# Graph network layer: edge sums per node, MLP and layer normalisation

A Trainium2 kernel in raw Bass, and a series of changes to it. Each change is traced through the code, then its result is given.

The kernel sums edge features per node by source and by destination and feeds the sums, together with `x`, through a small MLP with normalisation. Its main loop walks 98 chunks of up to 2,048 edges: 27 SHARING pairs, 7 node groups of three SUMMING pairs, and one PLAIN pair. The scalar and vector engines split the fp32 features into three bf16 parts in `parts`, the vector engine builds one-hot and equality matrices, and the tensor engine spreads node numbers into the PSUM tile `ps_nodes` and multiplies those matrices with the features into `ps_pay`, `ps_win` and `ps_share`. Buffers indexed by `b` alternate from chunk to chunk. Counted semaphores alone order the engines; some start above zero, for example `s_quad` at 5, which is why chunk `c` is complete at `QUADS * c + 9`.

## The inputs

The reference program's inputs, by name, type and shape:

~~~text
x: float32 [6250, 64]
src: int32 [200000]
dst: int32 [200000]
edge_attr_64: float32 [200000, 64]
L0_gnn_W1: float32 [192, 256]
L0_gnn_b1: float32 [256]
L0_gnn_W2: float32 [256, 64]
L0_gnn_b2: float32 [64]
~~~

## The kernel

This version passes the check below. Parts that the changes do not touch are left out, as marked.

~~~python
from contextlib import ExitStack
import concourse.bass as bass
from concourse import mybir
from concourse.alu_op_type import AluOpType as ALU
N_NODES = 6250
N_EDGES = 200000
D = 64
D_HID = 256
P = 128
EPS = 1e-05
COLS = 16
QUAD = 4
QUADS = COLS // QUAD
CHUNK = P * COLS
N_CHUNKS = -(-N_EDGES // CHUNK)
LAST_EDGES = N_EDGES - (N_CHUNKS - 1) * CHUNK
LAST_PARTS = LAST_EDGES // COLS
PAD = CHUNK - LAST_EDGES
PAIRS = N_CHUNKS // 2
assert N_CHUNKS % 2 == 0 and LAST_EDGES % COLS == 0 and PAD <= LAST_EDGES
OUT_TABLES = 4
TABLE_ROWS = 6400
SPARE = N_NODES
ZERO_TIMES = 5
assert TABLE_ROWS >= N_NODES + P and TABLE_ROWS % P == 0
NT = N_NODES // P
N_TILES = NT + 1
REST = N_NODES - NT * P
GT = 4
assert NT % (2 * GT) == 0
SHARE = 5
SHARE_FROM = COLS - SHARE
GROUP_BLOCKS = 7
GROUP_NODES = GROUP_BLOCKS * P
NODE_GROUPS = -(-N_NODES // GROUP_NODES)
UNITS = 6
SHARE_CHUNKS = N_CHUNKS - 2 - NODE_GROUPS * UNITS
SHARE_PAIRS = SHARE_CHUNKS // 2
UNIT_TILES = SHARE_CHUNKS // UNITS
SLOT_W = 3 * D + 2
OH_BUFS = 3
assert SHARE_CHUNKS % 2 == 0 and SHARE_CHUNKS % UNITS == 0 and UNIT_TILES % OH_BUFS == 0
assert NODE_GROUPS * GROUP_NODES <= TABLE_ROWS
ALL_TABLES = OUT_TABLES + 1
POW = 60
def build(nc, x, src, dst, edges, w1, b1, w2, b2, consts, out):
    fp32 = mybir.dt.float32
    bf16 = mybir.dt.bfloat16
    i32 = mybir.dt.int32
    ACT = mybir.ActivationFunctionType
    AX = mybir.AxisListType
    fp16 = mybir.dt.float16
    out_tab = nc.dram_tensor("out_tables", (ALL_TABLES * TABLE_ROWS, D), fp32, kind="Internal").ap()
    slot_tab = nc.dram_tensor("slot_tiles", (NODE_GROUPS, P, SHARE_CHUNKS * SLOT_W), bf16, kind="Internal").ap()
    in_tab = nc.dram_tensor("in_table", (TABLE_ROWS, D), fp32, kind="Internal").ap()
    with ExitStack() as ctx:
        def sb(name, shape, dt=fp32):
            return ctx.enter_context(nc.sbuf_tensor(name, shape, dt))
        def ps(name, shape):
            return ctx.enter_context(nc.psum_tensor(name, shape, fp32))
        def sem(name):
            return ctx.enter_context(nc.semaphore(name))
# ... lines 63 to 71 left out
        group_slot = cst[:, 3 * P + 4 + GROUP_NODES + NODE_GROUPS:3 * P + 4 + GROUP_NODES + 2 * NODE_GROUPS]
        iota_h = sb("iota_h", [P, GROUP_NODES], fp16)
        above_bf = sb("above_bf", [P, P], bf16)
        nothing = sb("nothing", [P, 6 * D], bf16)
        ones_bf = sb("ones_bf", [P, P], bf16)
        slot = sb("slot", [P, SHARE_CHUNKS, SHARE])
        share_nodes = sb("share_nodes", [P, SHARE_CHUNKS, SHARE, 2], bf16)
        fullest = sb("fullest", [P, 1])
# ... lines 80 to 110 left out
        with ExitStack() as early:
            def sb_early(name, shape, dt=fp32):
                return early.enter_context(nc.sbuf_tensor(name, shape, dt))
# ... lines 114 to 122 left out
        with ExitStack() as middle:
            def sb_middle(name, shape, dt=fp32):
                return middle.enter_context(nc.sbuf_tensor(name, shape, dt))
# ... lines 126 to 131 left out
        with ExitStack() as late:
            def sb_late(name, shape, dt=fp32):
                return late.enter_context(nc.sbuf_tensor(name, shape, dt))
# ... lines 135 to 150 left out
        ps_winT = bank[3][0:D, 0:P]
        ps_share = bank[4:8]
        s_cst = sem("s_cst")
        s_row = [sem(f"s_row{n}") for n in range(2)]
# ... lines 155 to 166 left out
        s_hi_rows = sem("s_hi_rows")
        s_feat = [sem(f"s_feat{b}") for b in range(2)]
        s_hi = sem("s_hi")
        s_rest = sem("s_rest")
        s_mid = sem("s_mid")
        s_lo = sem("s_lo")
        s_nodes = sem("s_nodes")
        s_same = sem("s_same")
        s_hot = sem("s_hot")
        s_rel = sem("s_rel")
        s_pay = sem("s_pay")
        s_quad = sem("s_quad")
        s_ev = sem("s_ev")
        s_wsum = sem("s_wsum")
        s_wT = sem("s_wT")
        s_wadd = sem("s_wadd")
        s_rep = sem("s_rep")
        s_tgt = sem("s_tgt")
        s_free = sem("s_free")
        s_tab = [sem(f"s_tab{k}") for k in range(OUT_TABLES)]
        s_in = sem("s_in")
        s_inl = sem("s_inl")
        s_in_ready = sem("s_in_ready")
        s_inT = sem("s_inT")
        s_ranks = sem("s_ranks")
        s_nodes_in = sem("s_nodes_in")
        s_to_slot = sem("s_to_slot")
        s_slot = sem("s_slot")
        s_slot_ev = sem("s_slot_ev")
        s_slot_out = [sem(f"s_slot_out{b}") for b in range(2)]
        s_slot_in = [sem(f"s_slot_in{b}") for b in range(2)]
        s_slot_rel = sem("s_slot_rel")
        s_to_node = sem("s_to_node")
        s_tile = sem("s_tile")
        s_sums = sem("s_sums")
        s_flush = sem("s_flush")
        s_share_out = sem("s_share_out")
        s_tail = sem("s_tail")
        s_ina = sem("s_ina")
        s_agg = sem("s_agg")
        GROUPS = NT // GT
        x_out = [sb(f"x_out{b}", [P, GT, 2 * D]) for b in range(2)]
        stats = sb("stats", [P, GT, 6])
        mv = sb("mv", [P, GT, 2])
        var_eps = sb("var_eps", [P, GT])
        minus_half = sb("minus_half", [P, GT])
        in_now = sb("in_now", [P, D])
# ... lines 214 to 230 left out
        PRE_FLAG = 24
        W_LOADS = 5
        block = ctx.enter_context(nc.Block())
        class Mode:
            def __init__(self, n, cols=COLS, window=False, share=False, sums=False, only=0):
                self.n, self.cols, self.window, self.share, self.sums, self.only = n, cols, window, share, sums, only
                self.quads = [(QUAD * q, min(QUAD, cols - QUAD * q)) for q in range(-(-cols // QUAD))]
        SHARING = Mode(0, SHARE_FROM, window=True, share=True)
        SUMMING = Mode(0, window=True, sums=True)
        PLAIN = Mode(0, window=True)
        BY_DST = Mode(1)
        SHARE_BY_SRC = Mode(0, only=SHARE_FROM)
        SHARE_QUADS = len(SHARING.quads)
        assert SHARE_QUADS % 2 == 1
        def quad_no(c, mode):
            return SHARE_QUADS * c if mode is SHARING else QUADS * c - (QUADS - SHARE_QUADS) * SHARE_CHUNKS
        def quad_buf(q, b, mode):
            return (b + q) % 2 if mode is SHARING else q % 2
        def main_loop(e, pair, before_group=None, after_group=None):
            with e.Fori(0, SHARE_PAIRS) as i:
                pair(i, SHARING, None)
            with e.Fori(0, NODE_GROUPS) as g:
                if before_group:
                    before_group(g)
                with e.Fori(0, UNITS // 2) as k:
                    pair(g * (UNITS // 2) + k + SHARE_PAIRS, SUMMING, (g, k))
                if after_group:
                    after_group(g)
            pair(PAIRS - 1, PLAIN, None)
        row_view = [v[0:(N_CHUNKS - 1) * CHUNK].rearrange("(c k) -> c k", k=CHUNK) for v in (src, dst)]
        ROUNDS = -(-NODE_GROUPS // 2)
        PRE_RANKS = 19
        def unit_tiles(q):
            return range(UNIT_TILES * q // QUADS, UNIT_TILES * (q + 1) // QUADS)
        TB = 5
        TBATCH = [(n, a, min(a + TB, COLS)) for n in range(2) for a in range(0, COLS, TB)]
        BATCHES = len(TBATCH) // 2
        def tiles_of(t, g, lead=0):
            if isinstance(g, int) and g == GROUPS:
                return t[lead + NT * P:lead + (NT + 1) * P, :]
            return t[bass.ds(g * (GT * P) + lead, GT * P), :].rearrange("(p t) d -> p (t d)", t=GT)
        def tiles_in(g):
            return 1 if isinstance(g, int) and g == GROUPS else GT
        def tile_cols(t, g, n):
            return t[:, bass.ds(g * GT, n), :]
        def all_groups(e, group):
            with e.Fori(0, GROUPS // 2 - 1) as j:
                for b in range(2):
                    group(j, 2 * j + b, b)
            for g in range(GROUPS - 2, GROUPS + 1):
                group(g // 2, g, g % 2)
        @block.sync
        def _(e):
# ... lines 284 to 291 left out
            def load_chunks(pair, first_chunk, last_pair):
                for b in range(2):
                    c = first_chunk + b
                    e.wait_ge(s_rest, c + 1)
                    if last_pair and b == 1:
                        e.wait_ge(s_pad, 1 if first_chunk == N_CHUNKS - 2 else 2)
                        e.dma_start(feat[b][0:LAST_PARTS, :, :],
                                    edges[(N_CHUNKS - 1) * CHUNK:N_EDGES, :].rearrange(
# ... lines 300 to 305 left out
            def load_pair(i, mode, at):
# ... lines 307 to 313 left out
                for b in range(2):
                    u = UNITS * g + 2 * k + b
                    e.wait_ge(s_tile, UNIT_TILES * (u + 1) + 1)
                    e.dma_start(slots_in[b][:, :, :].rearrange("p t w -> p (t w)"),
                                slot_tab[bass.ds(g, 1), :, bass.ds((2 * k + b) * (UNIT_TILES * SLOT_W), UNIT_TILES * SLOT_W)
# ... lines 319 to 327 left out
            with e.If(again > 0):
# ... lines 329 to 333 left out
                with e.Fori(0, N_TILES) as i:
                    e.wait_ge(s_ina, i + 1)
                    e.dma_start(in_now[:, :], in_tab[bass.ds(i * P, P), :]).then_inc(s_inl, 16)
            def load_group(g, b):
                n = tiles_in(g)
                for k in range(ALL_TABLES):
                    e.dma_start(tabs[b][:, k, 0:n * D], tiles_of(out_tab, g, k * TABLE_ROWS)).then_inc(s_load[b], 16)
            def group(j, g, b):
                if not isinstance(g, int) or g + 2 <= GROUPS:
                    e.wait_ge(s_sum, g + 1)
                    load_group(g + 2, b)
                e.wait_ge(s_ln, g + 1)
                if isinstance(g, int) and g == GROUPS:
                    e.dma_start(out[NT * P:N_NODES, :], xs[0:REST, NT, :]).then_inc(s_out, 16)
                else:
                    e.dma_start(tiles_of(out, g), tile_cols(xs, g, GT).rearrange("p r d -> p (r d)")).then_inc(s_out, 16)
# ... lines 350 to 357 left out
        def _(e):
# ... lines 359 to 362 left out
            def clear(table, s):
                e.dma_start(table.rearrange("(p t r) d -> p t (r d)", p=P, t=ZERO_TIMES),
                            zeros[:, :, :].to_broadcast([P, ZERO_TIMES, zeros.shape[2]])).then_inc(s, 16)
# ... lines 366 to 368 left out
            def uses(k, cols):
                return len(range(k, cols, OUT_TABLES))
# ... lines 371 to 394 left out
            def add_pair(i, mode, at):
                for b in range(2):
                    add_chunk(2 * i + b, b, mode)
            main_loop(e, add_pair)
            for k in range(OUT_TABLES):
                e.wait_ge(s_tab[k], 16 * (uses(k, COLS) * (N_CHUNKS - SHARE_CHUNKS) + uses(k, SHARE_FROM) * SHARE_CHUNKS + 1))
            e.wait_ge(s_pre, PRE_FLAG)
            again = e.value_load(flag_i[0:1, 0:1], min_val=0, max_val=1)
            with e.If(again > 0):
# ... lines 404 to 406 left out
                with e.Fori(2 * PAIRS, 2 * PAIRS + SHARE_PAIRS) as i:
                    add_pair(i, SHARE_BY_SRC, None)
                e.wait_ge(s_in, 16 * (COLS * (N_CHUNKS + SHARE_CHUNKS) + 1))
                e.sem_inc(s_ina, 1)
            e.sem_inc(s_agg, 1)
            def group(j, g, b):
                e.wait_ge(s_ag, g + 1)
                e.nop(nofuse=True)
                e.tensor_tensor(rstd[:, 0:tiles_in(g)], var_eps[:, 0:tiles_in(g)], minus_half[:, 0:tiles_in(g)],
                                ALU.pow).then_inc(s_rs, 1)
            all_groups(e, group)
        @block.scalar
        def _(e):
# ... lines 420 to 443 left out
            def split_hi(i, c, b):
                e.wait_ge(s_feat[b], 16 * (i + 1))
                e.wait_ge(s_quad, QUADS * c + 1)
                e.activation(parts[b][:, :, 1:1 + D], feat[b][:, :, :], ACT.Copy).then_inc(s_hi, 1)
            def split_mid(c, b):
                e.wait_ge(s_rest, c + 3)
                e.activation(parts[b][:, :, 1 + D:1 + 2 * D], rest[b][:, :, :], ACT.Copy).then_inc(s_mid, 1)
            def chunk(i, c, b, mode, ahead):
                if ahead:
                    split_hi(i + b, c + 1, 1 - b)
                if mode.share:
                    e.activation(parts[b][:, SHARE_FROM:COLS, 1 + 3 * D:1 + SLOT_W],
                                 share_nodes[:, bass.ds(c, 1), :, :].rearrange("p a k w -> p (a k) w"),
                                 ACT.Copy).then_inc(s_nodes_in, 1)
                e.wait_ge(s_free, c + 1)
                for q, (t, n) in enumerate(mode.quads):
                    e.wait_ge(s_pay, quad_no(c, mode) + q + 1)
                    quad = ps_pay[:, 0:n * (D + 1)].rearrange("p (t d) -> p t d", d=D + 1)
                    e.activation(payload[b][:, t:t + n, :], quad[:, :, 1:D + 1], ACT.Copy)
                    e.activation(weights[b][:, t:t + n], quad[:, :, 0], ACT.Copy).then_inc(s_ev, 1)
                    if ahead and q == 0:
                        split_mid(c + 1, 1 - b)
                if mode.share:
                    e.wait_ge(s_slot_out[b], 16 * (i + 1))
                    for r in range(ROUNDS):
                        e.wait_ge(s_slot, ROUNDS * c + r + 1)
                        n = min(2, NODE_GROUPS - 2 * r)
                        e.activation(slots_out[b][:, 2 * r:2 * r + n, :],
                                     ps_share[r % 2][:, 0:n * SLOT_W].rearrange("p (g w) -> p g w", w=SLOT_W),
                                     ACT.Copy).then_inc(s_slot_ev, 1)
                    e.wait_ge(s_slot_ev, ROUNDS * c + ROUNDS + 2)
                    e.dma_start(slot_tab[:, :, bass.ds(c * SLOT_W, SLOT_W)].rearrange("g p w -> p g w"),
                                slots_out[b][:, :, :]).then_inc(s_slot_out[b], 16)
            def chunk_pair(i, mode, at):
                for b in range(2):
                    chunk(i, 2 * i + b, b, mode, mode is not PLAIN or b == 0)
            def store_group(g):
                e.wait_ge(s_flush, g + 2)
                e.dma_start(out_tab[bass.ds(g * GROUP_NODES + OUT_TABLES * TABLE_ROWS, GROUP_NODES), :].rearrange(
                    "(a p) d -> p a d", p=P), group_sum[:, :, :]).then_inc(s_share_out, 16)
            def prologue(pair):
                split_hi(pair, 2 * pair, 0)
                split_mid(2 * pair, 0)
# ... lines 487 to 504 left out
            def out_of_transposes(g, b):
                n = tiles_in(g) * P
                e.wait_ge(s_nt, g + 1)
                e.activation(aggT[D:2 * D, bass.ds(g * (GT * P), n)], bank[b][D:2 * D, 0:n], ACT.Copy)
                e.activation(xT[b][:, 0:n], bank[b][0:D, 0:n], ACT.Copy).then_inc(s_cat, 1)
            def group(j, g, b):
                n = tiles_in(g) * P
                e.wait_ge(s_o, g + 1)
                for m in range(2):
                    e.wait_ge(s_h, 2 * g + m + 1)
                    e.activation(hid[:, m, 0:n], bank[4 + m][:, 0:n], ACT.Relu,
                                 bias=b1s[:, m:m + 1]).then_inc(s_relu, 1)
                if not isinstance(g, int) or g < GROUPS:
                    out_of_transposes(g + 1, 1 - b)
# ... lines 519 to 522 left out
        def _(e):
            steps = [0]
            def step(ins):
                steps[0] += 1
                ins.then_inc(s_pre, 1)
                e.wait_ge(s_pre, steps[0])
# ... lines 529 to 564 left out
            e.wait_ge(s_one, 6)
            share = cols_f[0][:, 0:SHARE_CHUNKS, SHARE_FROM:COLS]
            whole = [P, SHARE_CHUNKS * SHARE]
            step(e.tensor_copy(node_i[:, :, :], share))
            step(e.tensor_scalar(node_hi_i[:, :, :], node_i[:, :, :], 0x1F80, None, ALU.bitwise_and))
            e.tensor_copy(share_nodes[:, :, :, 0], node_hi_i[:, :, :])
            e.tensor_tensor(share_nodes[:, :, :, 1], node_i[:, :, :], node_hi_i[:, :, :], ALU.subtract)
            for k in range(SHARE):
                last = e.tensor_tensor(
                    from_group[:, :, k, :],
                    cols_f[0][:, 0:SHARE_CHUNKS, SHARE_FROM + k:SHARE_FROM + k + 1].to_broadcast(
                        [P, SHARE_CHUNKS, NODE_GROUPS + 1]),
                    group_first.rearrange("p (a g) -> p a g", a=1).to_broadcast([P, SHARE_CHUNKS, NODE_GROUPS + 1]),
                    ALU.is_ge)
            step(last)
            step(e.tensor_tensor(in_group[:, :, :, :].rearrange("p c k g -> p (c k) g"),
                                 from_group[:, :, :, 0:NODE_GROUPS].rearrange("p c k g -> p (c k) g"),
                                 from_group[:, :, :, 1:].rearrange("p c k g -> p (c k) g"), ALU.subtract))
            for k in range(SHARE):
                step(e.tensor_tensor(before[:, :, k + 1, :], before[:, :, k, :], in_group[:, :, k, :], ALU.add))
            e.wait_ge(s_ranks, 1)
            ranks = bank[6][:, 0:SHARE_CHUNKS * NODE_GROUPS].rearrange("p (c g) -> p c g", g=NODE_GROUPS)
            step(e.tensor_tensor(first_slot[:, :, :], ranks, group_slot.rearrange("p (a g) -> p a g", a=1).to_broadcast(
                [P, SHARE_CHUNKS, NODE_GROUPS]), ALU.add))
            step(e.tensor_reduce(fullest[:, :], bank[7][:, 0:SHARE_CHUNKS * NODE_GROUPS], AX.X, ALU.max))
            step(e.tensor_scalar(fullest[:, :], fullest[:, :], P + 0.5, None, ALU.is_gt))
            step(e.tensor_tensor(shift[:, :], shift[:, :], fullest[:, :], ALU.max))
            step(e.tensor_copy(flag_i[:, :], shift[:, :]))
            assert steps[0] == PRE_FLAG, steps
            step(e.tensor_scalar(shift[:, :], shift[:, :], float(1 << 14), None, ALU.mult))
            for k in range(SHARE):
                last = e.tensor_tensor(place[:, :, k, :], before[:, :, k, :], first_slot[:, :, :], ALU.add)
            step(last)
            step(e.tensor_tensor(place[:, :, :, :].rearrange("p c k g -> p (c k g)"),
                                 place[:, :, :, :].rearrange("p c k g -> p (c k g)"),
                                 in_group[:, :, :, :].rearrange("p c k g -> p (c k g)"), ALU.mult))
            step(e.tensor_reduce(slot[:, :, :].rearrange("p c k -> p (c k)"),
                                 place[:, :, :, :].rearrange("p c k g -> p (c k) g"), AX.X, ALU.add))
            step(e.tensor_scalar(slot[:, :, :], slot[:, :, :], shift[:, 0:1], None, ALU.subtract))
            step(e.tensor_scalar(off_base[:, :], base[:, :], shift[:, 0:1], None, ALU.subtract))
            e.wait_ge(s_te, 2 * BATCHES)
            e.wait_ge(s_one, 6)
            def split_rest(c, b):
                e.wait_ge(s_hi, c + 1)
                e.tensor_tensor(rest[b][:, :, :], feat[b][:, :, :], parts[b][:, :, 1:1 + D],
                                ALU.subtract).then_inc(s_rest, 1)
            def split_lo(c, b):
                e.wait_ge(s_mid, c + 1)
                e.tensor_tensor(parts[b][:, :, 1 + 2 * D:1 + 3 * D], rest[b][:, :, :],
                                parts[b][:, :, 1 + D:1 + 2 * D], ALU.subtract).then_inc(s_lo, 1)
            def add_window(c, b, d):
                at = e.value_load(win_at[0:1, bass.ds(d, 1)], min_val=0, max_val=N_NODES)
                e.wait_ge(s_wT, c + 1)
                e.wait_ge(s_wadd, c + 2)
                e.tensor_tensor(aggT[0:D, bass.ds(at, P)], aggT[0:D, bass.ds(at, P)], ps_winT,
                                ALU.add).then_inc(s_wadd, 1)
            def tiles_to_nodes(u, b, tiles):
                for i in tiles:
                    e.wait_ge(s_tile, UNIT_TILES * u + i + 2 - OH_BUFS + 2 * UNIT_TILES)
                    e.nop(nofuse=True)
                    e.tensor_scalar(to_node[i % OH_BUFS][:, :], iota_h[:, :], slot_rel[b][:, i:i + 1], None,
                                    ALU.is_equal).then_inc(s_to_node, 1)
            def chunk(c, b, d, mode, ahead, group, u):
                if mode.window:
                    e.wait_ge(s_quad, QUADS * c + 1)
                    e.tensor_scalar(rel[b][:, :], cols_f[1][:, bass.ds(d, 1), :].rearrange("p a j -> p (a j)"),
                                    off_base[:, bass.ds(d, 1)], None, ALU.subtract).then_inc(s_rel, 1)
                for q in range(QUADS):
                    e.wait_ge(s_quad, QUADS * c + q + 4)
                    if q < len(mode.quads):
                        t, n = mode.quads[q]
                        e.wait_ge(s_nodes, quad_no(c, mode) + q + 1)
                        own = cols_f[mode.n][:, bass.ds(d, 1), t:t + n].rearrange(
                            "p a (j k) -> p (a j) k", k=1).to_broadcast([P, n, P])
                        e.tensor_tensor(same[quad_buf(q, b, mode)][:, 0:n, :],
                                        ps_nodes[:, 0:n * P].rearrange("p (j k) -> p j k", k=P),
                                        own, ALU.is_equal).then_inc(s_same, 1)
                    if mode.window:
                        if q == 0:
                            e.wait_ge(s_rel, c + 1)
                        for j in range(QUAD):
                            hot = e.tensor_scalar(onehot[q % 2][:, j, :], iota_bf[:, :],
                                                  rel[b][:, QUAD * q + j:QUAD * q + j + 1], None, ALU.is_equal)
                        hot.then_inc(s_hot, 1)
                    if mode.share and q < 3:
                        for k in range(2 * q, min(2 * q + 2, SHARE)):
                            last = e.tensor_scalar(to_slot[b][:, k, :], iota_h[:, :],
                                                   slot[:, bass.ds(c, 1), k:k + 1].rearrange("p a k -> p (a k)"),
                                                   None, ALU.is_equal)
                        if q == 2:
                            last.then_inc(s_to_slot, 1)
                    if mode.sums:
                        if q == 0:
                            e.wait_ge(s_slot_in[b], group[1])
                            e.nop(nofuse=True)
                            e.scalar_tensor_tensor(slot_rel[b][:, :], slots_in[b][:, :, 3 * D],
                                                   group_first[:, bass.ds(group[0], 1)], slots_in[b][:, :, 3 * D + 1],
                                                   ALU.subtract, ALU.add).then_inc(s_slot_rel, 1)
                            e.wait_ge(s_slot_rel, u + 1)
                        tiles_to_nodes(u, b, unit_tiles(q))
                    if ahead and q == 0:
                        split_rest(c + 1, 1 - b)
                    if mode.window and q == 1:
                        add_window(c, b, d)
                    if ahead and q == 2:
                        split_lo(c + 1, 1 - b)
                e.wait_ge(s_ev, quad_no(c, mode) + len(mode.quads) + 2)
                e.wait_ge(s_free, c + 1)
                n = mode.cols
                e.tensor_scalar(repeated[:, 0:n], weights[b][:, 0:n], unweight, 2.5, ALU.mult, ALU.is_ge).then_inc(s_rep, 1)
                e.wait_ge(s_rep, c + 1)
                first = mode.only
                ins = e.scalar_tensor_tensor(target[b][:, first:n], repeated[:, first:n], spare_row[:, 0:1],
                                             cols_f[mode.n][:, bass.ds(d, 1), first:n].rearrange("p a j -> p (a j)"),
                                             ALU.mult, ALU.max)
                if first:
                    ins = e.tensor_copy(target[b][:, 0:first], spare_row[:, 0:1].to_broadcast([P, first]))
                ins.then_inc(s_tgt, 1)
                if mode.window:
                    e.wait_ge(s_quad, QUADS * c + 9)
                    e.tensor_reduce(win_sum[b][:, :], ps_win[:, 0:3 * D].rearrange("p (k d) -> p d k", k=3),
                                    AX.X, ALU.add).then_inc(s_wsum, 1)
            def pad(c):
                e.wait_ge(s_rest, c + 1)
                e.memset(feat[1][64:P, :, :], 0.0).then_inc(s_pad, 1)
            def chunk_pair(i, mode, at, less=0):
                if mode is PLAIN:
                    pad(2 * i + 1)
                for b in range(2):
                    g, k = at or (0, 0)
                    chunk(2 * i + b, b, 2 * i + b - less, mode, mode is not PLAIN or b == 0,
                          at and (g, (UNITS // 2 * g + k + 1) * 16), UNITS * g + 2 * k + b)
            def flush(g):
                e.wait_ge(s_sums, g + 1)
                e.wait_ge(s_share_out, 16 * (g + 1))
                for k in range(4):
                    n = min(2, GROUP_BLOCKS - 2 * k)
                    last = e.tensor_reduce(group_sum[:, 2 * k:2 * k + n, :],
                                           ps_share[k][:, 0:n * 3 * D].rearrange("p (a k d) -> p a d k", k=3, d=D),
                                           AX.X, ALU.add)
                last.then_inc(s_flush, 1)
            def prologue(c):
                split_rest(c, 0)
                split_lo(c, 0)
            prologue(0)
            main_loop(e, chunk_pair, after_group=flush)
            add_window(N_CHUNKS, 0, N_CHUNKS)
            again = e.value_load(flag_i[0:1, 0:1], min_val=0, max_val=1)
            with e.If(again > 0):
# ... lines 714 to 718 left out
                with e.Fori(PAIRS, 2 * PAIRS - 1) as i:
                    chunk_pair(i, BY_DST, None, N_CHUNKS)
                pad(4 * PAIRS - 1)
                for b in range(2):
                    chunk(4 * PAIRS - 2 + b, b, N_CHUNKS - 2 + b, BY_DST, b == 0, None, 0)
                prologue(4 * PAIRS)
                with e.Fori(2 * PAIRS, 2 * PAIRS + SHARE_PAIRS - 1) as i:
                    chunk_pair(i, SHARE_BY_SRC, None, 2 * N_CHUNKS)
                for b in range(2):
                    c = 2 * (2 * PAIRS + SHARE_PAIRS - 1) + b
                    chunk(c, b, c - 2 * N_CHUNKS, SHARE_BY_SRC, b == 0, None, 0)
                e.wait_ge(s_wadd, N_CHUNKS + 3)
                with e.Fori(0, N_TILES) as i:
# ... lines 732 to 738 left out
            def sum_tables(j, g, b):
                n = tiles_in(g)
                e.tensor_copy(x_out[b][:, 0:n, 0:D], tile_cols(xs, g, n)).then_inc(s_xg, 1)
                e.wait_ge(s_load[b], 16 * ALL_TABLES * (j + 1))
                e.tensor_reduce(x_out[b][:, 0:n, D:2 * D],
                                tabs[b][:, :, 0:n * D].rearrange("p k (r d) -> p r d k", d=D),
                                AX.X, ALU.add).then_inc(s_sum, 1)
# ... lines 746 to 779 left out
        def _(e):
# ... lines 781 to 793 left out
            e.matmul(bank[4][:, 0:N_CHUNKS], ones[0:N_CHUNKS, :], diag[:, :], start=True, stop=True)
            e.matmul(bank[5][:, 0:1], ones[0:N_CHUNKS, :], wide[:, :], start=True, stop=True).then_inc(s_b, 1)
            e.wait_ge(s_pre, PRE_RANKS)
            counts = before[:, :, SHARE, :]
            e.matmul(bank[6][:, 0:SHARE_CHUNKS * NODE_GROUPS], above_bf[:, :], counts, start=True, stop=True)
            e.matmul(bank[7][:, 0:SHARE_CHUNKS * NODE_GROUPS], ones_bf[:, :], counts, start=True, stop=True).then_inc(s_ranks, 1)
            e.wait_ge(s_te, 2 * BATCHES)
            e.wait_ge(s_pre, PRE_FLAG)
            def window_to_columns(c, b):
                e.wait_ge(s_wsum, c + 2)
                e.wait_ge(s_wadd, c + 2)
                e.nop(nofuse=True)
                e.transpose(ps_winT, win_sum[1 - b][:, :], ident).then_inc(s_wT, 1)
            def spread(d, q, n):
                row = ident_bf[0:N_CHUNKS, bass.ds(d, 1)].to_broadcast([N_CHUNKS, P])
                for k, part in enumerate((rows_hi[n], rows_lo[n])):
                    v = part[:, :].rearrange("c (p q j) -> c q j p", q=QUADS, j=QUAD)
                    last = e.matmul(ps_nodes[:, :], row, v[:, q, :, :], start=(k == 0), stop=(k == 1))
                last.then_inc(s_nodes, 1)
            def slot_round(c, b, r):
                e.wait_ge(s_slot_ev, ROUNDS * c + r + 1)
                if r == 0:
                    e.wait_ge(s_to_slot, c + 1)
                    e.wait_ge(s_nodes_in, c + 1)
                for g in range(2 * r, min(2 * r + 2, NODE_GROUPS)):
                    o = g % 2 * SLOT_W
                    for k in range(SHARE):
                        last = e.matmul(ps_share[r % 2][:, o:o + SLOT_W], to_slot[b][:, k, g * P:(g + 1) * P],
                                        parts[b][:, SHARE_FROM + k, 1:], start=(k == 0), stop=(k == SHARE - 1))
                last.then_inc(s_slot, 1)
            def sum_tile(u, b, i):
                e.wait_ge(s_to_node, UNIT_TILES * u + i + 1)
                for a in range(GROUP_BLOCKS):
                    last = e.matmul(ps_share[a // 2][:, a % 2 * 3 * D:(a % 2 + 1) * 3 * D],
                                    to_node[i % OH_BUFS][:, a * P:(a + 1) * P], slots_in[b][:, i, 0:3 * D],
                                    start=False, stop=False)
                last.then_inc(s_tile, 1)
            def zero_sums(g):
                e.wait_ge(s_flush, g + 1)
                e.wait_ge(s_slot_ev, ROUNDS * SHARE_CHUNKS + 2)
                for k in range(4):
                    e.matmul(ps_share[k][:, 0:6 * D], nothing[:, 0:P], nothing[:, :], start=True, stop=False)
            def end_sums(g):
                for k in range(4):
                    last = e.matmul(ps_share[k][:, 0:6 * D], nothing[:, 0:P], nothing[:, :], start=False, stop=True)
                last.then_inc(s_sums, 1)
            def chunk(c, b, d, mode, u):
                spread(d, 0, mode.n)
                e.wait_ge(s_lo, c + 1)
                for q in range(QUADS):
                    if q < len(mode.quads):
                        t0, n = mode.quads[q]
                        e.wait_ge(s_same, quad_no(c, mode) + q + 1)
                        if q + 1 < len(mode.quads):
                            spread(d, q + 1, mode.n)
                        e.wait_ge(s_ev, quad_no(c, mode) + q + 2)
                        for j in range(n):
                            t = t0 + j
                            o = j * (D + 1)
                            w = same[quad_buf(q, b, mode)][:, j, :]
                            e.matmul(ps_pay[:, o:o + D + 1], w, parts[b][:, t, 0:1 + D], start=True, stop=False)
                            for k in (1, 2):
                                last = e.matmul(ps_pay[:, o + 1:o + D + 1], w,
                                                parts[b][:, t, 1 + k * D:1 + (k + 1) * D], start=False, stop=(k == 2))
                        last.then_inc(s_pay, 1)
                    if mode.window and q == 0:
                        window_to_columns(c, b)
                    if mode.share and q == QUADS - 1:
                        for r in range(ROUNDS):
                            slot_round(c, b, r)
                    if mode.sums:
                        for i in unit_tiles(q):
                            sum_tile(u, b, i)
                    if mode.window:
                        e.wait_ge(s_hot, QUADS * c + q + 1)
                        for j in range(QUAD):
                            t = QUAD * q + j
                            last = e.matmul(ps_win[:, 0:3 * D], onehot[q % 2][:, j, :], parts[b][:, t, 1:1 + 3 * D],
                                            start=(t == 0), stop=(t == COLS - 1))
                        last.then_inc(s_quad, 1)
                    else:
                        e.drain().then_inc(s_quad, 1)
            def chunk_pair(i, mode, at, less=0):
                g, k = at or (0, 0)
                for b in range(2):
                    chunk(2 * i + b, b, 2 * i + b - less, mode, UNITS * g + 2 * k + b)
            e.wait_ge(s_hi_rows, 1)
            e.wait_ge(s_lo_rows, 1)
            main_loop(e, chunk_pair, before_group=zero_sums, after_group=end_sums)
            window_to_columns(N_CHUNKS, 0)
            again = e.value_load(flag_i[0:1, 0:1], min_val=0, max_val=1)
            with e.If(again > 0):
                e.wait_ge(s_hi_rows, 2)
                e.wait_ge(s_lo_rows, 3)
                with e.Fori(PAIRS, 2 * PAIRS) as i:
                    chunk_pair(i, BY_DST, None, N_CHUNKS)
                with e.Fori(2 * PAIRS, 2 * PAIRS + SHARE_PAIRS) as i:
                    chunk_pair(i, SHARE_BY_SRC, None, 2 * N_CHUNKS)
                with e.Fori(0, N_TILES) as i:
                    e.wait_ge(s_inl, 16 * i + 16)
                    e.wait_ge(s_ina, i + 1)
                    e.nop(nofuse=True)
                    e.transpose(bank[0][0:D, 0:P], in_now[:, :], ident).then_inc(s_inT, 1)
            e.sem_inc(s_tail, 1)
            def transposes(g, b):
                e.wait_ge(s_sum, g + 1)
                e.wait_ge(s_xg, g + 1)
                n = tiles_in(g)
                for t in range(n):
                    last = e.transpose(bank[b][:, t:n * P:n], x_out[b][:, t, :], ident)
                last.then_inc(s_nt, 1)
            def group(j, g, b):
                n = tiles_in(g)
                e.wait_ge(s_cat, g + 1)
                for m in range(2):
                    h = bank[4 + m][:, 0:n * P]
                    e.matmul(h, w1io[:, m * P:(m + 1) * P], aggT[:, bass.ds(g * (GT * P), n * P)],
                             start=True, stop=False)
                    e.matmul(h, w1x[:, m * P:(m + 1) * P], xT[b][:, 0:n * P], start=False, stop=True).then_inc(s_h, 1)
                if not isinstance(g, int) or g < GROUPS:
                    transposes(g + 1, 1 - b)
                e.wait_ge(s_relu, 2 * g + 2)
# ... lines 916 to 926 left out
def kernel(x, src, dst, edge_attr_64, L0_gnn_W1, L0_gnn_b1, L0_gnn_W2, L0_gnn_b2):
# ... lines 928 to 931 left out
    consts = np.concatenate([np.eye(P, dtype=np.float32), np.tile(part.T, (P, 1)),
                             np.exp2(POW - part), np.exp2(part - POW), part, (part < part.T),
                             np.tile(np.arange(GROUP_NODES), (P, 1)),
                             np.tile(np.arange(NODE_GROUPS + 1) * GROUP_NODES, (P, 1)),
                             np.tile(np.arange(NODE_GROUPS) * P, (P, 1))], axis=1).astype(np.float32)
# ... lines 937 to 940 left out
    args = [nc.dram_tensor(k, v.shape, mybir.dt.from_np(v.dtype), kind="ExternalInput").ap()
            for k, v in arrays.items()]
    out = nc.dram_tensor("out", (N_NODES, D), mybir.dt.float32, kind="ExternalOutput").ap()
# ... lines 944 to 947 left out
~~~

## The check

Each version is built for the chip and then run in the instruction-level simulator with its race detector on. The run must end, and the outputs must be finite and agree with the reference within bounds. A version can fail by a data race (a PSUM bank conflict among them), a semaphore race, a deadlock, NaN or inf, wrong values, a read of memory that it has not written, or a refusal by the build. The simulator fills memory that was never written with NaN and refuses most reads of bytes that still belong to an earlier tile.

## Change 1, to the kernel above

~~~diff
--- before.py
+++ after.py
@@ -176,6 +176,7 @@
         s_rel = sem("s_rel")
         s_pay = sem("s_pay")
         s_quad = sem("s_quad")
+        s_win = sem("s_win")
         s_ev = sem("s_ev")
         s_wsum = sem("s_wsum")
         s_wT = sem("s_wT")
@@ -681,7 +682,7 @@
                     ins = e.tensor_copy(target[b][:, 0:first], spare_row[:, 0:1].to_broadcast([P, first]))
                 ins.then_inc(s_tgt, 1)
                 if mode.window:
-                    e.wait_ge(s_quad, QUADS * c + 9)
+                    e.wait_ge(s_win, c + 1)
                     e.tensor_reduce(win_sum[b][:, :], ps_win[:, 0:3 * D].rearrange("p (k d) -> p d k", k=3),
                                     AX.X, ALU.add).then_inc(s_wsum, 1)
             def pad(c):
@@ -837,8 +838,9 @@
                 for k in range(4):
                     last = e.matmul(ps_share[k][:, 0:6 * D], nothing[:, 0:P], nothing[:, :], start=False, stop=True)
                 last.then_inc(s_sums, 1)
-            def chunk(c, b, d, mode, u):
-                spread(d, 0, mode.n)
+            def chunk(c, b, d, mode, u, more):
+                if not mode.window:
+                    spread(d, 0, mode.n)
                 e.wait_ge(s_lo, c + 1)
                 for q in range(QUADS):
                     if q < len(mode.quads):
@@ -858,27 +860,32 @@
                         last.then_inc(s_pay, 1)
                     if mode.window and q == 0:
                         window_to_columns(c, b)
-                    if mode.share and q == QUADS - 1:
-                        for r in range(ROUNDS):
-                            slot_round(c, b, r)
-                    if mode.sums:
-                        for i in unit_tiles(q):
-                            sum_tile(u, b, i)
                     if mode.window:
                         e.wait_ge(s_hot, QUADS * c + q + 1)
                         for j in range(QUAD):
                             t = QUAD * q + j
                             last = e.matmul(ps_win[:, 0:3 * D], onehot[q % 2][:, j, :], parts[b][:, t, 1:1 + 3 * D],
                                             start=(t == 0), stop=(t == COLS - 1))
-                        last.then_inc(s_quad, 1)
+                        last.then_inc(s_win if q == QUADS - 1 else s_quad, 1)
+                        if q == QUADS - 1:
+                            if more:
+                                spread(d + 1, 0, mode.n)
+                            if mode.share:
+                                for r in range(ROUNDS):
+                                    slot_round(c, b, r)
+                            e.nop(nofuse=True).then_inc(s_quad, 1)
+                        if mode.sums:
+                            for i in unit_tiles(q):
+                                sum_tile(u, b, i)
                     else:
                         e.drain().then_inc(s_quad, 1)
             def chunk_pair(i, mode, at, less=0):
                 g, k = at or (0, 0)
                 for b in range(2):
-                    chunk(2 * i + b, b, 2 * i + b - less, mode, UNITS * g + 2 * k + b)
+                    chunk(2 * i + b, b, 2 * i + b - less, mode, UNITS * g + 2 * k + b, mode is not PLAIN or b == 0)
             e.wait_ge(s_hi_rows, 1)
             e.wait_ge(s_lo_rows, 1)
+            spread(0, 0, 0)
             main_loop(e, chunk_pair, before_group=zero_sums, after_group=end_sums)
             window_to_columns(N_CHUNKS, 0)
             again = e.value_load(flag_i[0:1, 0:1], min_val=0, max_val=1)
~~~

The change adds `s_win` for the last window matmul and for the `tensor_reduce` wait, issues the next chunk's `spread` early, moves slot and sum work later, and puts the fourth `s_quad` increment on a `nop`. Two things are to be checked: whether every buffer released by that `s_quad` count is no longer being read, and whether `ps_nodes` is free when `spread(d + 1, 0, mode.n)` writes it.

`s_quad` starts at 5, because the kernel's own reduce waits for chunk `c` at `QUADS * c + 9`. `split_hi` for chunk 56 waits for 225, the fourth increment of chunk 54, and then writes `parts[0]`. Chunk 54 is the first SUMMING chunk, and that increment now sits on `e.nop(nofuse=True).then_inc(s_quad, 1)`. The Trainium skill, page "PSUM — Partial Sum Buffer", states that a nop runs on the sequencer, so its increment can fire while dispatched matmuls are still in flight.

The scalar engine's other signal from chunk 54 is `s_pay`, raised before the window matmuls of quad 3. Those matmuls can still be reading `parts[0]` when `split_hi` overwrites it. SHARING chunks escape, because the scalar engine has already waited there for four `s_slot` rounds issued behind the window matmuls.

`ps_nodes` is read by the `tensor_tensor` that raises `s_same`. The tensor engine waits for that count on every quad before `spread(d + 1, 0, mode.n)`, so this place holds. `parts` is lost to an unordered write.

Verdict: it fails with a data race.

Result: the version failed with a data race.

~~~text
RaceCondition: Single-core race (core 0)
WRITE(parts0) without proper synchronization with prior op READ(parts0) which is PE instruction #5066, but this WRITE is only synchronized with PE instructions through #5065.
Prior Instruction I-4587 :  PE Matmult wait:S[s_hot]>=R[PE_tmp_4584] out=[dt.float32@bank2_set:[[512, 128], [1, 192]]] in=[dt.bfloat16@parts0_set+2341:[[3120, 128], [1, 192]], dt.bfloat16@onehot1_set:[[512, 128], [1, 128]]] start_tensor_calc=False stop_tensor_calc=False tile_size=(128, 128) tile_position=(0, 0) 
Current Instruction I-2058 : ACT Activation wait:S[s_quad]>=R[Activation_tmp_2055] out=[dt.bfloat16@parts0_set+1:[[3120, 128], [195, 16], [1, 64]]] in=[dt.float32@feat0_set:[[1024, 128], [1, 1024]], 0, 1, 0] func=ActivationFunctionType.Copy  update:S[s_hi]++1
~~~

## Change 2, to the kernel above

~~~diff
--- before.py
+++ after.py
@@ -198,7 +198,6 @@
         s_slot_rel = sem("s_slot_rel")
         s_to_node = sem("s_to_node")
         s_tile = sem("s_tile")
-        s_sums = sem("s_sums")
         s_flush = sem("s_flush")
         s_share_out = sem("s_share_out")
         s_tail = sem("s_tail")
@@ -695,7 +694,7 @@
                     chunk(2 * i + b, b, 2 * i + b - less, mode, mode is not PLAIN or b == 0,
                           at and (g, (UNITS // 2 * g + k + 1) * 16), UNITS * g + 2 * k + b)
             def flush(g):
-                e.wait_ge(s_sums, g + 1)
+                e.wait_ge(s_tile, UNITS * UNIT_TILES * (g + 1) + 2 * UNIT_TILES + 1)
                 e.wait_ge(s_share_out, 16 * (g + 1))
                 for k in range(4):
                     n = min(2, GROUP_BLOCKS - 2 * k)
@@ -830,13 +829,8 @@
                 last.then_inc(s_tile, 1)
             def zero_sums(g):
                 e.wait_ge(s_flush, g + 1)
-                e.wait_ge(s_slot_ev, ROUNDS * SHARE_CHUNKS + 2)
                 for k in range(4):
                     e.matmul(ps_share[k][:, 0:6 * D], nothing[:, 0:P], nothing[:, :], start=True, stop=False)
-            def end_sums(g):
-                for k in range(4):
-                    last = e.matmul(ps_share[k][:, 0:6 * D], nothing[:, 0:P], nothing[:, :], start=False, stop=True)
-                last.then_inc(s_sums, 1)
             def chunk(c, b, d, mode, u):
                 spread(d, 0, mode.n)
                 e.wait_ge(s_lo, c + 1)
@@ -879,7 +873,7 @@
                     chunk(2 * i + b, b, 2 * i + b - less, mode, UNITS * g + 2 * k + b)
             e.wait_ge(s_hi_rows, 1)
             e.wait_ge(s_lo_rows, 1)
-            main_loop(e, chunk_pair, before_group=zero_sums, after_group=end_sums)
+            main_loop(e, chunk_pair, before_group=zero_sums)
             window_to_columns(N_CHUNKS, 0)
             again = e.value_load(flag_i[0:1, 0:1], min_val=0, max_val=1)
             with e.If(again > 0):
~~~

The change removes `s_sums` and `end_sums`, makes `flush` wait on `s_tile`, and drops the `s_slot_ev` wait from `zero_sums`. Two things are to be checked: whether the `s_tile` threshold in `flush` is reached only after the group's last `sum_tile` matmul, and whether the scalar engine's last slot-round reads of `ps_share` are complete before the matmuls of `zero_sums` write it.

The load of unit `u` waits for `UNIT_TILES * (u + 1) + 1`, which stands for unit `u - 2` being finished, so `s_tile` starts at 19. A group adds 6 * 9 = 54. The threshold in `flush` is 54 * (g + 1) + 19, and the increment sits on the last matmul of `sum_tile`. It is reached only with the group's last tile.

`store_group` waits for `g + 2`, so `s_flush` starts at 1 and `zero_sums(0)` passes its only wait at once. Before it stands SHARING chunk 53. Its rounds 2 and 3 write `ps_share[0]` and `ps_share[1]`. `s_slot_ev` starts at 2, and the last wait in `slot_round`, `ROUNDS * c + r + 1` with r = 3, covers the scalar engine's copies only through round 1.

The copy of round 2 can therefore still be reading `ps_share[0]`, which is `bank[4]`, when `zero_sums(0)` writes that bank. The Trainium skill, page "PSUM — Partial Sum Buffer", says that two engines in one bank and quadrant collide unarbitrated. Round 3 leaves the same hole in `bank[5]`.

Verdict: it fails with a data race.

Result: the version failed with a data race.

~~~text
PsumBankConflict: PSUM bank conflict (core 0): PE WRITE(bank4) and the earlier Activation READ(bank4) both use PSUM bank 4, partitions 0-31, and nothing orders them: the earlier instruction is Activation instruction #775 and engine PE is only synchronized with Activation instructions through #774. Two engines may not access one 2048-byte PSUM bank within the same 32-partition quadrant at the same time, reads included and whether or not their bytes overlap (here partitions 0-127 on Activation and 0-127 on PE): the bank is one single-ported RAM per partition and the hardware does not arbitrate. On trn2 the NEFF runs to completion and NRT reports TRAINIUM_NC_ERROR_TYPE_PSUM_COLLISION (NRT_EXEC_COMPLETED_WITH_ERR, code 1004), a colliding read can return corrupted data and a colliding Activation or DVE write is mostly dropped; measured for every pairing of a PE write, an Activation read or write and a DVE read or write in one block, clean across quadrants and across banks. Order the two with a semaphore wait, or put them on different banks. (neuron-cc's scheduler fences such pairs, in a pass concourse does not run; Tile serializes the accesses to each PSUM bank.)
[cut]
~~~

## Change 3, to the kernel above

~~~diff
--- before.py
+++ after.py
@@ -176,6 +176,7 @@
         s_rel = sem("s_rel")
         s_pay = sem("s_pay")
         s_quad = sem("s_quad")
+        s_win = sem("s_win")
         s_ev = sem("s_ev")
         s_wsum = sem("s_wsum")
         s_wT = sem("s_wT")
@@ -837,8 +838,9 @@
                 for k in range(4):
                     last = e.matmul(ps_share[k][:, 0:6 * D], nothing[:, 0:P], nothing[:, :], start=False, stop=True)
                 last.then_inc(s_sums, 1)
-            def chunk(c, b, d, mode, u):
-                spread(d, 0, mode.n)
+            def chunk(c, b, d, mode, u, more):
+                if not mode.window:
+                    spread(d, 0, mode.n)
                 e.wait_ge(s_lo, c + 1)
                 for q in range(QUADS):
                     if q < len(mode.quads):
@@ -858,27 +860,32 @@
                         last.then_inc(s_pay, 1)
                     if mode.window and q == 0:
                         window_to_columns(c, b)
-                    if mode.share and q == QUADS - 1:
-                        for r in range(ROUNDS):
-                            slot_round(c, b, r)
-                    if mode.sums:
-                        for i in unit_tiles(q):
-                            sum_tile(u, b, i)
                     if mode.window:
                         e.wait_ge(s_hot, QUADS * c + q + 1)
                         for j in range(QUAD):
                             t = QUAD * q + j
                             last = e.matmul(ps_win[:, 0:3 * D], onehot[q % 2][:, j, :], parts[b][:, t, 1:1 + 3 * D],
                                             start=(t == 0), stop=(t == COLS - 1))
-                        last.then_inc(s_quad, 1)
+                        last.then_inc(s_win if mode.share and q == QUADS - 1 else s_quad, 1)
+                        if q == QUADS - 1:
+                            if more:
+                                spread(d + 1, 0, mode.n)
+                            if mode.share:
+                                for r in range(ROUNDS):
+                                    slot_round(c, b, r)
+                                e.drain().then_inc(s_quad, 1)
+                        if mode.sums:
+                            for i in unit_tiles(q):
+                                sum_tile(u, b, i)
                     else:
                         e.drain().then_inc(s_quad, 1)
             def chunk_pair(i, mode, at, less=0):
                 g, k = at or (0, 0)
                 for b in range(2):
-                    chunk(2 * i + b, b, 2 * i + b - less, mode, UNITS * g + 2 * k + b)
+                    chunk(2 * i + b, b, 2 * i + b - less, mode, UNITS * g + 2 * k + b, mode is not PLAIN or b == 0)
             e.wait_ge(s_hi_rows, 1)
             e.wait_ge(s_lo_rows, 1)
+            spread(0, 0, 0)
             main_loop(e, chunk_pair, before_group=zero_sums, after_group=end_sums)
             window_to_columns(N_CHUNKS, 0)
             again = e.value_load(flag_i[0:1, 0:1], min_val=0, max_val=1)
~~~

The change issues the next chunk's first `spread` early, moves slot rounds and sum tiles behind the window matmuls, and in share mode splits the last signal between `s_win` and a drain's `s_quad`. Two things are to be checked: whether `ps_nodes` has been fully read when `spread(d + 1, 0, mode.n)` writes it, and whether `s_quad` still rises by four per chunk, after the reads it covers.

`ps_nodes` is read by the `tensor_tensor` that raises `s_same`. SHARING has 3 quads per chunk, SUMMING and PLAIN have 4, and the tensor engine waits for `quad_no(c, mode) + q + 1` on each of them before it reaches the early `spread`. The last read is complete by then. `spread(0, 0, 0)` serves chunk 0, and `more` is false only for the last PLAIN chunk, so `s_nodes` still totals 54 * 3 + 44 * 4 = 338.

In SUMMING and PLAIN four window matmuls raise `s_quad`. In SHARING three do, and the fourth increment sits on `e.drain()`, behind four slot rounds. The Trainium skill, page "PSUM — Partial Sum Buffer", says that a drain waits for the engine to go idle, so all reads of `parts` and `to_slot`, and the writes of `ps_win`, are over.

Sum tiles now follow the fourth increment, but they read `to_node` and `slots_in`, which `s_tile` guards. The slot rounds wait for `s_to_slot`, `s_nodes_in` and `s_slot_ev`, all raised before their engines need this drain, so no circle forms.

Verdict: it passes the check.

Result: the version passed the check.

## Change 4, on top of change 3

~~~diff
--- before.py
+++ after.py
@@ -682,7 +682,10 @@
                     ins = e.tensor_copy(target[b][:, 0:first], spare_row[:, 0:1].to_broadcast([P, first]))
                 ins.then_inc(s_tgt, 1)
                 if mode.window:
-                    e.wait_ge(s_quad, QUADS * c + 9)
+                    if mode.share:
+                        e.wait_ge(s_win, c + 1)
+                    else:
+                        e.wait_ge(s_quad, QUADS * c + 9)
                     e.tensor_reduce(win_sum[b][:, :], ps_win[:, 0:3 * D].rearrange("p (k d) -> p d k", k=3),
                                     AX.X, ALU.add).then_inc(s_wsum, 1)
             def pad(c):
@@ -860,6 +863,12 @@
                         last.then_inc(s_pay, 1)
                     if mode.window and q == 0:
                         window_to_columns(c, b)
+                    if mode.share and q == QUADS - 1:
+                        for r in range(ROUNDS):
+                            slot_round(c, b, r)
+                    if mode.sums:
+                        for i in unit_tiles(q):
+                            sum_tile(u, b, i)
                     if mode.window:
                         e.wait_ge(s_hot, QUADS * c + q + 1)
                         for j in range(QUAD):
~~~

The change makes share-mode `tensor_reduce` wait on `s_win` and adds `slot_round` and `sum_tile` calls before the window matmuls, beside those already behind them. Two things are to be checked: whether `s_slot` and `s_tile` advance per chunk by the amounts their waiters count, and whether every wait inside `slot_round` and `sum_tile` can be met at each place where they are called.

In SHARING, `slot_round` now runs for r = 0 to 3 at two places of one chunk, so `s_slot` rises by 8. The scalar engine counts `ROUNDS * c + r + 1`, which is 4 per chunk, and makes four copies. In SUMMING `s_tile` likewise rises by 18 per unit where its waiters count 9, and every tile is added twice. That second fault lies behind the 27 SHARING pairs and is met later.

Inside `slot_round` the wait is `ROUNDS * c + r + 1` on `s_slot_ev`, which starts at 2. In chunk 0 the first set's round 3 has waited for 4, the copies of rounds 0 and 1. The second set's round 0 waits for 1, a count long since reached.

So after the window matmuls and the `spread`, which wait for none of the scalar engine's slot copies, round 0 writes `ps_share[0]` again. The scalar engine's copy of the first set's round 2 reads that same bank, ordered only behind that round's own `s_slot`. The write and the read share `bank[4]` unordered.

Verdict: it fails with a data race.

Result: the version failed with a data race.

~~~text
PsumBankConflict: PSUM bank conflict (core 0): Activation READ(bank4) and the earlier PE WRITE(bank4) both use PSUM bank 4, partitions 0-31, and nothing orders them: the earlier instruction is PE instruction #139 and engine Activation is only synchronized with PE instructions through #118. Two engines may not access one 2048-byte PSUM bank within the same 32-partition quadrant at the same time, reads included and whether or not their bytes overlap (here partitions 0-127 on PE and 0-127 on Activation): the bank is one single-ported RAM per partition and the hardware does not arbitrate. On trn2 the NEFF runs to completion and NRT reports TRAINIUM_NC_ERROR_TYPE_PSUM_COLLISION (NRT_EXEC_COMPLETED_WITH_ERR, code 1004), a colliding read can return corrupted data and a colliding Activation or DVE write is mostly dropped; measured for every pairing of a PE write, an Activation read or write and a DVE read or write in one block, clean across quadrants and across banks. Order the two with a semaphore wait, or put them on different banks. (neuron-cc's scheduler fences such pairs, in a pass concourse does not run; Tile serializes the accesses to each PSUM bank.)
[cut]
~~~

## Change 5, on top of change 3

~~~diff
--- before.py
+++ after.py
@@ -682,7 +682,10 @@
                     ins = e.tensor_copy(target[b][:, 0:first], spare_row[:, 0:1].to_broadcast([P, first]))
                 ins.then_inc(s_tgt, 1)
                 if mode.window:
-                    e.wait_ge(s_quad, QUADS * c + 9)
+                    if mode.share:
+                        e.wait_ge(s_win, c + 1)
+                    else:
+                        e.wait_ge(s_quad, QUADS * c + 9)
                     e.tensor_reduce(win_sum[b][:, :], ps_win[:, 0:3 * D].rearrange("p (k d) -> p d k", k=3),
                                     AX.X, ALU.add).then_inc(s_wsum, 1)
             def pad(c):
@@ -866,14 +869,14 @@
                             t = QUAD * q + j
                             last = e.matmul(ps_win[:, 0:3 * D], onehot[q % 2][:, j, :], parts[b][:, t, 1:1 + 3 * D],
                                             start=(t == 0), stop=(t == COLS - 1))
-                        last.then_inc(s_win if mode.share and q == QUADS - 1 else s_quad, 1)
+                        last.then_inc(s_win if q == QUADS - 1 else s_quad, 1)
                         if q == QUADS - 1:
                             if more:
                                 spread(d + 1, 0, mode.n)
                             if mode.share:
                                 for r in range(ROUNDS):
                                     slot_round(c, b, r)
-                                e.drain().then_inc(s_quad, 1)
+                            e.nop(nofuse=True).then_inc(s_quad, 1)
                         if mode.sums:
                             for i in unit_tiles(q):
                                 sum_tile(u, b, i)
~~~

The change signals `s_win` from the last window matmul in every window mode, puts the fourth `s_quad` increment on a `nop`, and makes only share-mode `tensor_reduce` wait on `s_win`. Two things are to be checked: whether the `s_quad` wait outside share mode guarantees that `ps_win` is complete, and whether the `nop` releases `onehot`, `parts` and `to_slot` only after their last reads.

Outside share mode the reduce waits for `QUADS * c + 9` on `s_quad`. That fourth increment now sits on `e.nop(nofuse=True)`, a sequencer instruction, which can fire when the window matmuls are dispatched but not complete. `ps_win` is therefore not guaranteed for SUMMING and PLAIN.

The same count releases `parts`. In chunk 54, the first SUMMING chunk, `s_quad` goes from 221 to 224 on three matmuls and to 225 on the nop. `split_hi` for chunk 56 waits for 225 and writes `parts[0]`. Its engine's last other news is `s_pay` of quad 3, raised before that quad's window matmuls, which read `parts[0]`. Write and read are unordered. This is met before the reduce: the scalar engine goes from its last `s_ev` copy to `split_hi`, while the vector engine waits for that `s_ev` and then still computes `repeated` and `target`.

In SHARING, `s_win` on the last window matmul protects `onehot` and the older `to_slot`, and four `s_slot` waits protect `parts`. The first SUMMING chunk is where `parts` breaks.

Verdict: it fails with a data race.

Result: the version failed with a data race.

~~~text
RaceCondition: Single-core race (core 0)
WRITE(parts0) without proper synchronization with prior op READ(parts0) which is PE instruction #5066, but this WRITE is only synchronized with PE instructions through #5065.
Prior Instruction I-4591 :  PE Matmult wait:S[s_hot]>=R[PE_tmp_4588] out=[dt.float32@bank2_set:[[512, 128], [1, 192]]] in=[dt.bfloat16@parts0_set+2341:[[3120, 128], [1, 192]], dt.bfloat16@onehot1_set:[[512, 128], [1, 128]]] start_tensor_calc=False stop_tensor_calc=False tile_size=(128, 128) tile_position=(0, 0) 
Current Instruction I-2058 : ACT Activation wait:S[s_quad]>=R[Activation_tmp_2055] out=[dt.bfloat16@parts0_set+1:[[3120, 128], [195, 16], [1, 64]]] in=[dt.float32@feat0_set:[[1024, 128], [1, 1024]], 0, 1, 0] func=ActivationFunctionType.Copy  update:S[s_hi]++1
~~~

## Change 6, on top of change 3

~~~diff
--- before.py
+++ after.py
@@ -682,7 +682,10 @@
                     ins = e.tensor_copy(target[b][:, 0:first], spare_row[:, 0:1].to_broadcast([P, first]))
                 ins.then_inc(s_tgt, 1)
                 if mode.window:
-                    e.wait_ge(s_quad, QUADS * c + 9)
+                    if mode.share:
+                        e.wait_ge(s_win, c + 1)
+                    else:
+                        e.wait_ge(s_quad, QUADS * c + 9)
                     e.tensor_reduce(win_sum[b][:, :], ps_win[:, 0:3 * D].rearrange("p (k d) -> p d k", k=3),
                                     AX.X, ALU.add).then_inc(s_wsum, 1)
             def pad(c):
~~~

The change makes the `tensor_reduce` of `ps_win` wait on `s_win` in share mode and keeps its `s_quad` wait in the other window modes. Two things are to be checked: whether `s_win` reaches `c + 1` only when chunk `c`'s window matmuls are complete, and whether the reduce may run beside the later `spread` and `slot_round` matmuls without touching a PSUM bank they write.

`s_win` is raised by one line only, on the window matmul with j = 3 of q = 3 in share mode. SHARING chunks are 0 to 53, each adding one, and the reduce asks for `c + 1`, at most 54. The increment sits on the matmul itself, and matmuls complete in program order, so all sixteen window matmuls of chunk `c` have landed. SUMMING and PLAIN keep `QUADS * c + 9`, which their own last window matmul reaches.

Beside the reduce, `spread` writes `ps_nodes`, four times 128 fp32 columns, a whole 2 KiB bank. `slot_round` writes `ps_share`, which is `bank[4:8]`. `ps_win` lies outside those banks: in SUMMING its `start=(t == 0)` matmuls run between `sum_tile` matmuls that accumulate in `ps_share`. The next write of `ps_win` waits for `s_hot` of chunk `c + 1`, raised behind this reduce on the same vector queue.

The vector engine also gives up its wait for the drain here. The `to_slot` buffer it writes next was read in chunk `c - 1`, before the matmul that raised `s_win`, and `onehot[1]` has its own `s_quad` wait.

Verdict: it passes the check.

Result: the version passed the check.

## Change 7, to the kernel above

~~~diff
--- before.py
+++ after.py
@@ -695,7 +695,7 @@
                     chunk(2 * i + b, b, 2 * i + b - less, mode, mode is not PLAIN or b == 0,
                           at and (g, (UNITS // 2 * g + k + 1) * 16), UNITS * g + 2 * k + b)
             def flush(g):
-                e.wait_ge(s_sums, g + 1)
+                e.wait_ge(s_tile, UNITS * UNIT_TILES * (g + 1) + 2 * UNIT_TILES + 1)
                 e.wait_ge(s_share_out, 16 * (g + 1))
                 for k in range(4):
                     n = min(2, GROUP_BLOCKS - 2 * k)
~~~

The change makes `flush` wait for a count of `s_tile` instead of `s_sums`, while `end_sums` still issues its closing matmuls and increments `s_sums`. Two things are to be checked: whether the new threshold is reached only after the group's last `sum_tile`, and whether the matmuls of `end_sums` into `ps_share` are ordered against the reads by `flush`.

The load of unit `u` waits for `UNIT_TILES * (u + 1) + 1` on `s_tile` before it refills the buffer of unit `u - 2`, so `s_tile` starts at 19. Each group adds 6 * 9 = 54, and the new threshold for group 0 is 54 + 19 = 73. The increment sits on the last matmul of `sum_tile`, so it is reached only when the group's last tile is in. This place holds.

On the tensor engine, the last chunk's sum tiles are followed by four window matmuls and then by `end_sums`, which writes `ps_share[k][:, 0:6 * D]` in all four banks. Only `s_sums` marks the end of those matmuls, and nothing waits for it any more. The vector engine's reduce of `ps_win` has just waited for the last window matmul. Then `flush` finds `s_tile` at 73 and starts to read `ps_share[0]`.

That read and the first `end_sums` matmul use `bank[4]` on the same partitions with no order between them. PSUM does not arbitrate such a pair, so it is a bank collision even though the reader only wants finished sums.

Verdict: it fails with a data race.

Result: the version failed with a data race.

~~~text
PsumBankConflict: PSUM bank conflict (core 0): DVE READ(bank4) and the earlier PE WRITE(bank4) both use PSUM bank 4, partitions 0-31, and nothing orders them: the earlier instruction is PE instruction #5771 and engine DVE is only synchronized with PE instructions through #5770. Two engines may not access one 2048-byte PSUM bank within the same 32-partition quadrant at the same time, reads included and whether or not their bytes overlap (here partitions 0-127 on PE and 0-127 on DVE): the bank is one single-ported RAM per partition and the hardware does not arbitrate. On trn2 the NEFF runs to completion and NRT reports TRAINIUM_NC_ERROR_TYPE_PSUM_COLLISION (NRT_EXEC_COMPLETED_WITH_ERR, code 1004), a colliding read can return corrupted data and a colliding Activation or DVE write is mostly dropped; measured for every pairing of a PE write, an Activation read or write and a DVE read or write in one block, clean across quadrants and across banks. Order the two with a semaphore wait, or put them on different banks. (neuron-cc's scheduler fences such pairs, in a pass concourse does not run; Tile serializes the accesses to each PSUM bank.)
[cut]
~~~
